# A change to a kernel

A Trainium2 kernel in Tile for eight cores. Each change is traced through the code before it is run; then its result is given, and at the end why.

## The inputs

From the reference program:

~~~python
kernel_name = 'mk_decoder_preln_d1_seqx_r4_d61a82'
~~~

The reference program's inputs, by name, type and shape, before any split over the cores:

~~~text
x: bfloat16 [8, 100, 256]
ctx_768: bfloat16 [8, 361, 192]
L0_attn_a_logit: bfloat16 [256]
L0_attn_W_dx: bfloat16 [272, 256]
L0_attn_b_dx: bfloat16 [256]
L0_attn_W_x: bfloat16 [272, 256]
L0_attn_b_x: bfloat16 [256]
L0_attn_W_gx: bfloat16 [256, 256]
L0_attn_b_gx: bfloat16 [256]
L0_attn_W_ga: bfloat16 [256, 256]
L0_attn_b_ga: bfloat16 [256]
L0_attn_W_o: bfloat16 [256, 256]
L0_attn_b_o: bfloat16 [256]
L0_xattn_Wq: bfloat16 [256, 256]
L0_xattn_bq: bfloat16 [256]
L0_xattn_Wk: bfloat16 [192, 256]
L0_xattn_bk: bfloat16 [256]
L0_xattn_Wv: bfloat16 [192, 256]
L0_xattn_bv: bfloat16 [256]
L0_xattn_Wo: bfloat16 [256, 256]
L0_xattn_bo: bfloat16 [256]
L0_ffn_Wg: bfloat16 [256, 8]
L0_ffn_bg: bfloat16 [8]
L0_ffn_W1: bfloat16 [8, 256, 1024]
L0_ffn_b1: bfloat16 [8, 1024]
L0_ffn_W2: bfloat16 [8, 1024, 256]
L0_ffn_b2: bfloat16 [8, 256]
~~~

## The kernel

This version passes the check below.

~~~python
import numpy as np
import ml_dtypes
import concourse.bass as bass
from concourse import mybir
AF = mybir.ActivationFunctionType
OP = mybir.AluOpType
AX = mybir.AxisListType
BF = mybir.dt.bfloat16
F32 = mybir.dt.float32
U32 = mybir.dt.uint32
T = 100
D = 256
KV = 361
DC = 192
ET = mybir.EngineType
H = 8
E = 8
F = 1024
CAP = 240
GROUPS = [list(range(8))]
def input_shard_spec():
    ax = ("core_a", "core_b", "hbm")
    return {"x": (ax, None, None), "ctx_768": (ax, None, None)}
def _consts():
    c = np.ones((18, T), np.float32)
    pos = np.arange(T)[:, None]
    div = np.exp(np.arange(0, 16, 2) * (-np.log(10000.0) / 16))
    pe = np.zeros((T, 16))
    pe[:, 0::2] = np.sin(pos * div)
    pe[:, 1::2] = np.cos(pos * div)
    c[0:16] = pe.T / 100.0
    return c.astype(ml_dtypes.bfloat16)
def _rank_masks():
    m = np.zeros((8, 8, T), np.float32)
    for p in range(8):
        m[p, :p, :] = 1.0
    return m.astype(ml_dtypes.bfloat16)
def kernel(tc, ins, outs):
    nc = tc.nc
    out = outs[0]
    w = {k.replace("L0_", ""): v for k, v in ins.items()}
    cst_d = nc.inline_tensor(_consts(), name="cst_tab")
    msk_d = nc.inline_tensor(_rank_masks(), name="msk_tab")
    order = tc.manual_schedule(engines={ET.PE, ET.Activation, ET.DVE, ET.SP, ET.Pool})
    with tc.sbuf_pool(name="sb", bufs=1) as sb, tc.psum_pool(name="ps", bufs=1) as pp, order:
        def S(shape, dt=BF, name=None):
            return sb.tile(shape, dt, name=name)
        def P(bank, shape, dt=F32, name=None, off=0):
            return pp.tile(shape, dt, name=name, offset=bank * 2048 + off)
        def mm(o, l, r, start, stop, **kw):
            return nc.tensor.matmul(o, l, r, start=start, stop=stop, **kw)
        def col(v):
            return v[:].rearrange("(a p) -> p a", p=128)
        def row(v):
            return v[:].rearrange("(a n) -> a n", a=1)
        zt = S([128, 512], BF, "zt")
        nc.vector.memset(zt[:], 0.0)
        wxa = S([128, 256], BF, "wxa")
        nc.vector.memset(wxa[:], 0.0)
        pet_t = S([128, T], BF, "pet")
        nc.vector.memset(pet_t[:], 0.0)
        pet = pet_t[:]
        wda = S([128, 256], BF, "wda")
        nc.vector.memset(wda[:], 0.0)
        brow = S([128, 776], BF, "brow")
        nc.vector.memset(brow[:], 0.0)
        vb1 = S([128, 128], BF, "vb1")
        nc.vector.memset(vb1[:], 0.0)
        b2 = S([128, D], BF, "b2")
        nc.vector.memset(b2[:], 0.0)
        ones_t = S([128, 128], BF, "ones")
        nc.vector.memset(ones_t[:], 1.0)
        ones = ones_t[:]
        eps = S([T, 1], F32, "eps")
        nc.vector.memset(eps[:], 1e-5)
        half = S([128, 1], F32, "half")
        nc.vector.memset(half[:], 0.5)
        ebase = S([128, 1], F32, "ebase")
        nc.vector.memset(ebase[:], float(np.exp(-1.0)))
        quart = S([128, 1], F32, "quart")
        nc.vector.memset(quart[:], 0.25)
        x_sb = S([T, D], BF, "x_sb")
        nc.sync.dma_start(out=x_sb[:], in_=w["x"][0])
        al = S([128, 2], BF, "al")
        nc.scalar.dma_start(out=al[:], in_=col(w["attn_a_logit"]))
        ident_t = S([128, 128], BF, "ident")
        nc.gpsimd.memset(ident_t[:], 1.0)
        nc.gpsimd.affine_select(out=ident_t[:], in_=ident_t[:], pattern=[[1, 128]], base=0,
                                channel_multiplier=-1, compare_op=OP.is_equal, fill=0.0)
        ident = ident_t[:]
        def load2(eng, name, rows, cols, p=128):
            t = S([p, rows // p, cols], BF, name + "_sb")
            eng.dma_start(out=t[:], in_=w[name][0:rows, :].rearrange("(a p) c -> p a c", p=p))
            return t
        W1 = [S([128, 2, F], BF, f"W1_{e}") for e in range(E)]
        W2 = [S([128, 8, D], BF, f"W2_{e}") for e in range(E)]
        paced = []
        def wload(o, i):
            d = nc.sync.dma_start(out=o, in_=i)
            if len(paced) >= 5:
                tc.add_manual_dep(d.ins, paced[-5].ins.name,
                                  mybir.DependencyInfo(mybir.DependencyClass.Sync, mybir.DependencyReason.DATA),
                                  reason="keep the DMA queues short")
            paced.append(d)
        def load_w1(e, qs=(0, 1)):
            for q in qs:
                wload(W1[e][:, :, q * 512:(q + 1) * 512],
                      w["ffn_W1"][e][:, q * 512:(q + 1) * 512].rearrange("(a p) f -> p a f", p=128))
        def load_w2(e):
            for q in range(2):
                wload(W2[e][:, q * 4:(q + 1) * 4, :],
                      w["ffn_W2"][e][q * 512:(q + 1) * 512, :].rearrange("(a p) d -> p a d", p=128))
        Wx = load2(nc.sync, "attn_W_x", 256, 256)
        Wgx = load2(nc.sync, "attn_W_gx", 256, 256)
        Wga = load2(nc.sync, "attn_W_ga", 256, 256)
        Wk = load2(nc.sync, "xattn_Wk", 192, 256, 96)
        load_w1(0, (0,))
        nc.sync.dma_start(out=brow[0:1, 0:256], in_=row(w["attn_b_gx"]))
        nc.sync.dma_start(out=brow[0:1, 256:512], in_=row(w["attn_b_ga"]))
        Wq = load2(nc.sync, "xattn_Wq", 256, 256)
        ctx = S([128, 3, DC], BF, "ctx")
        nc.sync.dma_start(out=ctx[:120, :, :], in_=w["ctx_768"][0, 0:360, :].rearrange("(p a) c -> p a c", a=3))
        Wdx = load2(nc.sync, "attn_W_dx", 256, 256)
        Wo_r = load2(nc.sync, "attn_W_o", 256, 256)
        Wv = load2(nc.sync, "xattn_Wv", 192, 256, 96)
        load_w1(0, (1,))
        nc.sync.dma_start(out=vb1[0:64, :], in_=w["ffn_b1"][:, :].rearrange("e (a p) -> (e a) p", p=128))
        Wg = load2(nc.sync, "ffn_Wg", 256, E)
        Wo = load2(nc.sync, "xattn_Wo", 256, 256)
        load_w2(0)
        nc.sync.dma_start(out=b2[0:E, :], in_=w["ffn_b2"][:, :])
        for e in range(1, E - 2):
            load_w1(e)
            load_w2(e)
        load_w1(E - 2)
        load_w1(E - 1)
        load_w2(E - 2)
        for lo, hi in ((0, 4), (4, 6), (6, 8)):
            wload(W2[E - 1][:, lo:hi, :], w["ffn_W2"][E - 1][lo * 128:hi * 128, :].rearrange("(a p) d -> p a d", p=128))
        nc.gpsimd.dma_start(out=pet_t[0:18, :], in_=cst_d[:])
        nc.gpsimd.dma_start(out=wxa[0:16, :], in_=w["attn_W_x"][256:272, :])
        nc.gpsimd.dma_start(out=wxa[16:17, :], in_=row(w["attn_b_x"]))
        wps = [P(7, [128, 512], F32, "warm_ps")]
        def warm(n, cols=512):
            for _ in range(n):
                mm(wps[-1][:, :cols], zt[:, :128], zt[:, :cols], True, True)
        def stats(src, nm):
            st = S([T, 6], F32, nm + "_st")
            nc.vector.bn_stats(st[:], src)
            mv = S([T, 2], F32, nm + "_mv")
            nc.vector.bn_aggr(mv[:], st[:])
            return mv
        def rstd_act(mv, nm):
            lv = S([T, 1], F32, nm + "_lv")
            nc.scalar.activation(lv[:], mv[:, 1:2], AF.Sqrt, bias=eps[:])
            rs = S([T, 1], F32, nm + "_rs")
            nc.vector.reciprocal(rs[:], lv[:])
            return rs
        def apply(src, mv, rs, nm):
            o = S([T, D], BF, nm)
            nc.vector.tensor_scalar(o[:], src, mv[:, 0:1], rs[:], OP.subtract, OP.mult)
            return o
        def transpose2(src, bank, nm, copy=nc.vector.tensor_copy):
            tp = P(bank, [128, 2, T], BF, nm + "_tp")
            for j in range(2):
                nc.tensor.transpose(tp[:, j, :], src[:, j * 128:(j + 1) * 128], ident[:T, :T])
            dst = S([128, 2, T], BF, nm + "_T")
            copy(dst[:], tp[:])
            return dst
        warm(7)
        mv1 = stats(x_sb[:], "ln1")
        eal = S([128, 2], F32, "eal")
        nc.gpsimd.tensor_tensor(eal[:], ebase[:].to_broadcast([128, 2]), al[:], OP.pow)
        nc.gpsimd.dma_start(out=ctx[120:121, 0, :], in_=w["ctx_768"][0, 360:361, :])
        rs1 = rstd_act(mv1, "ln1")
        xn1 = apply(x_sb[:], mv1, rs1, "xn1")
        aexph = S([128, 2], F32, "aexph")
        nc.vector.tensor_scalar(aexph[:], eal[:], 2.0, 2.0, OP.mult, OP.add)
        nc.vector.reciprocal(aexph[:], aexph[:])
        sx2 = S([128, 2], F32, "sx2")
        nc.vector.scalar_tensor_tensor(sx2[:], aexph[:], -4.0, aexph[:], OP.mult, OP.mult)
        xT1 = transpose2(xn1, 1, "x1")
        nc.vector.tensor_scalar(sx2[:], sx2[:], 1.0, 0.0, OP.add, OP.max)
        sxh = S([128, 2], F32, "sxh")
        nc.scalar.activation(sxh[:], sx2[:], AF.Sqrt)
        nc.gpsimd.dma_start(out=wda[0:16, :], in_=w["attn_W_dx"][256:272, :])
        nc.gpsimd.dma_start(out=wda[16:17, :], in_=row(w["attn_b_dx"]))
        nc.gpsimd.dma_start(out=wda[17:18, :], in_=row(w["attn_b_o"]))
        bqT = S([128, 2], BF, "bqT")
        nc.gpsimd.dma_start(out=bqT[:], in_=col(w["xattn_bq"]))
        bvT = S([128, 2], BF, "bvT")
        nc.gpsimd.dma_start(out=bvT[:], in_=col(w["xattn_bv"]))
        nc.gpsimd.dma_start(out=brow[0:1, 512:768], in_=row(w["xattn_bo"]))
        nc.gpsimd.dma_start(out=brow[0:1, 768:776], in_=row(w["ffn_bg"]))
        msk = S([128, T], BF, "msk")
        nc.gpsimd.memset(msk[:], 0.0)
        call = S([128, 16], BF, "call")
        nc.gpsimd.memset(call[:], 0.0)
        gsb = S([T, 128], BF, "gsb")
        nc.gpsimd.memset(gsb[:], 0.0)
        strict_t = S([T, T], BF, "strict")
        nc.gpsimd.memset(strict_t[:], 1.0)
        nc.gpsimd.affine_select(out=strict_t[:], in_=strict_t[:], pattern=[[1, T]], base=0,
                                channel_multiplier=-1, compare_op=OP.is_gt, fill=0.0)
        strict = strict_t[:]
        iota_e = S([T, E], U32, "iota_e")
        nc.gpsimd.iota(iota_e[:], pattern=[[1, E]], base=0, channel_multiplier=0)
        pid = nc.gpsimd.partition_id()
        spid = nc.sync.partition_id()
        warm(1, 256)
        xhp = P(2, [128, 2, T], F32, "xhp")
        for j in range(2):
            cs = slice(j * 128, (j + 1) * 128)
            mm(xhp[:, j, :], Wx[:, 0, cs], xT1[:, 0, :], True, False)
            mm(xhp[:, j, :], Wx[:, 1, cs], xT1[:, 1, :], False, False)
            mm(xhp[:, j, :], wxa[:, cs], pet, False, True)
        wkTp = P(6, [128, 2, DC], BF, "wkTp")
        for a in range(2):
            for b in range(2):
                nc.tensor.transpose(wkTp[:, b, a * 96:(a + 1) * 96], Wk[:, a, b * 128:(b + 1) * 128], ident[:96, :96])
        wkT = S([128, 2, DC], BF, "wkT")
        xh = S([128, 2, T], BF, "xh")
        nc.vector.tensor_tensor(xh[:], xhp[:], sxh[:].unsqueeze(2).to_broadcast([128, 2, T]), OP.mult)
        nc.vector.tensor_copy(wkT[:], wkTp[:])
        gp = P(3, [128, 4, T], F32, "gp")
        for g, Wt in enumerate((Wgx, Wga)):
            for j in range(2):
                o = gp[:, g * 2 + j, :]
                mm(o, Wt[:, 0, j * 128:(j + 1) * 128], xh[:, 0, :], True, False)
                mm(o, Wt[:, 1, j * 128:(j + 1) * 128], xh[:, 1, :], False, False)
                mm(o, brow[:, g * 256 + j * 128:g * 256 + (j + 1) * 128], ones[:, :T], False, True)
        wqTp = P(5, [128, 2, 256], BF, "wqTp")
        for a in range(2):
            for b in range(2):
                nc.tensor.transpose(wqTp[:, b, a * 128:(a + 1) * 128], Wq[:, a, b * 128:(b + 1) * 128], ident)
        wqT = S([128, 2, 256], BF, "wqT")
        nc.vector.tensor_copy(wqT[:], wqTp[:])
        Ap = P(0, [96, 2, 256], F32, "Ap")
        for a in range(2):
            for j in range(2):
                mm(Ap[:, a, :], wkT[:, j, a * 96:(a + 1) * 96], wqT[:, j, :], j == 0, j == 1)
        sc = float(1.0 / np.sqrt(32.0))
        Ahi = S([96, 2, 256], BF, "Ahi")
        Alo = S([96, 2, 256], BF, "Alo")
        th = S([128, 4, T], F32, "th")
        nc.scalar.activation(th[:], gp[:], AF.Tanh, scale=0.5)
        ag = S([128, 2, T], F32, "ag")
        nc.vector.scalar_tensor_tensor(ag[:], th[:, 2:4, :], 1.0, aexph[:].unsqueeze(2).to_broadcast([128, 2, T]), OP.add, OP.mult)
        a2 = S([128, 2, T], F32, "a2")
        nc.vector.tensor_tensor(a2[:], ag[:], ag[:], OP.mult)
        om = S([128, 2, T], F32, "om")
        nc.scalar.activation(om[:], a2[:], AF.Sqrt, bias=quart[:], scale=-0.25)
        xg = S([128, 2, T], F32, "xg")
        nc.vector.scalar_tensor_tensor(xg[:], th[:, 0:2, :], 1.0, xh[:], OP.add, OP.mult)
        nc.vector.tensor_scalar(Ahi[:], Ap[:], sc, None, OP.mult)
        rows, offs, slot = (120, 120, 121), (0, 120, 240), (1, 2, 0)
        cTp = P(6, [96, 2, 384], BF, "cTp")
        for a in range(2):
            for t in range(3):
                n = rows[t]
                nc.tensor.transpose(cTp[:, a, offs[t]:offs[t] + n], ctx[:n, slot[t], a * 96:(a + 1) * 96], ident[:n, :n])
        cT = S([96, 2, KV], BF, "cT")
        ap_ = P(4, [T, D], F32, "attn_ps")
        mm(ap_[:], xT1[:, 0, :], Wdx[:, 0, :], True, False)
        mm(ap_[:], xT1[:, 1, :], Wdx[:, 1, :], False, False)
        wvTp = P(2, [128, 2, DC], BF, "wvTp")
        for a in range(2):
            for b in range(2):
                nc.tensor.transpose(wvTp[:, b, a * 96:(a + 1) * 96], Wv[:, a, b * 128:(b + 1) * 128], ident[:96, :96])
        nc.vector.tensor_tensor(xg[:], om[:], xg[:], OP.mult)
        As = S([96, 2, 256], F32, "As")
        nc.scalar.mul(As[:], Ap[:], sc)
        nc.gpsimd.tensor_tensor(Alo[:], As[:], Ahi[:], OP.subtract)
        nc.gpsimd.dma_start(out=msk[0:8, :], in_=msk_d[bass.ds(pid, 1), :, :].rearrange("a r t -> (a r) t"))
        identf = S([128, 128], F32, "identf")
        nc.gpsimd.tensor_copy(identf[:], ident)
        nc.scalar.copy(cT[:], cTp[:, :, 0:KV])
        wps.append(P(1, [128, 512], F32, "warm1"))
        warm(3)
        hs = S([128, 2, T], BF, "hs")
        for j in range(2):
            nc.vector.tensor_tensor_scan(hs[:, j, :], ag[:, j, :], xg[:, j, :], 0.0, OP.mult, OP.add)
        Mhi = S([128, 2, KV], BF, "Mhi")
        Mlo = S([128, 2, KV], BF, "Mlo")
        mps = [P(5 + j, [128, KV], F32, f"mp{j}") for j in range(2)]
        def m_part(A, first, last):
            for j in range(2):
                for a in range(2):
                    mm(mps[j][:], A[:, a, j * 128:(j + 1) * 128], cT[:, a, :], first and a == 0, last and a == 1)
        mm(ap_[:], pet, wda[:], False, False)
        mm(ap_[:], hs[:, 0, :], Wo_r[:, 0, :], False, False)
        mm(ap_[:], hs[:, 1, :], Wo_r[:, 1, :], False, True)
        m_part(Ahi, True, False)
        wvT = S([128, 2, DC], BF, "wvT")
        nc.vector.tensor_copy(wvT[:], wvTp[:])
        m_part(Alo, False, True)
        up = P(7, [96, 2], F32, "up")
        for a in range(2):
            for j in range(2):
                mm(up[:, a:a + 1], wkT[:, j, a * 96:(a + 1) * 96], bqT[:, j:j + 1], j == 0, j == 1)
        Bp = P(2, [96, 2, 256], F32, "Bp")
        for a in range(2):
            for j in range(2):
                mm(Bp[:, a, :], wvT[:, j, a * 96:(a + 1) * 96], Wo[:, j, :], j == 0, j == 1)
        x1 = S([T, D], F32, "x1")
        nc.vector.scalar_tensor_tensor(x1[:], ap_[:], 0.5, x_sb[:], OP.mult, OP.add)
        mv2 = stats(x1[:], "ln2")
        def mlo(j):
            nc.vector.tensor_tensor(Mlo[:, j, :], mps[j][:], Mhi[:, j, :], OP.subtract)
        lv2 = S([T, 1], F32, "lv2")
        nc.scalar.activation(lv2[:], mv2[:, 1:2], AF.Sqrt, bias=eps[:])
        nc.scalar.copy(Mhi[:, 0, :], mps[0][:])
        nc.scalar.copy(Mhi[:, 1, :], mps[1][:])
        u = S([96, 2], BF, "u")
        nc.scalar.mul(u[:], up[:], sc)
        rs2 = S([T, 1], F32, "rs2")
        nc.vector.reciprocal(rs2[:], lv2[:])
        xn2 = apply(x1[:], mv2, rs2, "xn2")
        mlo(0)
        xT2 = transpose2(xn2, 1, "x2")
        Bm = S([96, 2, 256], BF, "Bm")
        nc.scalar.copy(Bm[:, 0, :], Bp[:, 0, :])
        mlo(1)
        nc.vector.tensor_copy(Bm[:, 1, :], Bp[:, 1, :])
        sp = P(3, [T, KV], F32, "sp")
        for a in range(2):
            mm(sp[:], u[:, a:a + 1].to_broadcast([96, T]), cT[:, a, :], a == 0, False)
        for m in (Mhi, Mlo):
            for j in range(2):
                mm(sp[:], xT2[:, j, :], m[:, j, :], False, m is Mlo and j == 1)
        VW = S([128, 3, D], BF, "VW")
        vps = [P(5, [128, 2, D], F32, "vp01"), P(6, [128, D], F32, "vp2")]
        for t in range(3):
            n = rows[t]
            o = vps[0][:n, t, :] if t < 2 else vps[1][:n, :]
            for a in range(2):
                mm(o, cT[:, a, offs[t]:offs[t] + n], Bm[:, a, :], a == 0, a == 1)
        bop = P(4, [T, D], F32, "bop")
        mm(bop[:], ones[:, :T], brow[:, 512:768], True, False)
        for j in range(2):
            mm(bop[:], bvT[:, j:j + 1].to_broadcast([128, T]), Wo[:, j, :], False, j == 1)
        wps.append(P(2, [128, 512], F32, "warm2"))
        nmax = S([T, 1], F32, "nmax")
        nc.vector.tensor_reduce(nmax[:], sp[:], AX.X, OP.max, negate=True)
        pr = S([T, KV], BF, "pr")
        ssum = S([T, 2], F32, "ssum")
        nc.scalar.activation(pr[:, 0:240], sp[:, 0:240], AF.Exp, bias=nmax[:], accum_out=ssum[:, 0:1])
        nc.scalar.activation(pr[:, 240:KV], sp[:, 240:KV], AF.Exp, bias=nmax[:], accum_out=ssum[:, 1:2])
        nc.vector.tensor_copy(VW[:120, 0:2, :], vps[0][:120])
        x1b = S([T, D], F32, "x1b")
        nc.vector.tensor_tensor(x1b[:], bop[:], x1[:], OP.add)
        nc.scalar.copy(VW[:121, 2, :], vps[1][:121, :])
        pTps = [P(1, [128, 2, T], BF, "pTp01"), P(3, [128, T], BF, "pTp2")]
        pT = S([128, 3, T], BF, "pT")
        for t in range(3):
            n = rows[t]
            nc.tensor.transpose(pTps[0][:n, t, :] if t < 2 else pTps[1][:n, :], pr[:, offs[t]:offs[t] + n], ident[:T, :T])
        b1p = P(0, [128, 128], BF, "b1p")
        nc.tensor.transpose(b1p[:], vb1[:], ident)
        rp = P(7, [128, 2, 8], F32, "rp")
        mm(rp[:, 0, :], ones, Wg[:, 0, :], True, False)
        mm(rp[:, 0, :], ones, Wg[:, 1, :], False, True)
        mm(rp[:T, 1, :], ones[:, :T], brow[:, 768:776], True, True)
        nc.vector.tensor_copy(pT[:120, 0:2, :], pTps[0][:120])
        nc.vector.tensor_copy(pT[:121, 2, :], pTps[1][:121, :])
        rsum = S([T, 1], F32, "rsum")
        nc.vector.tensor_reduce(rsum[:], ssum[:], AX.X, OP.add)
        nc.vector.reciprocal(rsum[:], rsum[:])
        warm(1, 256)
        op_ = P(5, [T, D], F32, "xo_ps")
        for t in range(3):
            n = rows[t]
            mm(op_[:], pT[:n, t, :], VW[:n, t, :], t == 0, t == 2)
        warm(2)
        x2 = S([T, D], F32, "x2")
        nc.vector.scalar_tensor_tensor(x2[:], op_[:], rsum[:], x1b[:], OP.mult, OP.add)
        mv3 = stats(x2[:], "ln3")
        b1 = S([128, 64], F32, "b1")
        nc.vector.tensor_copy(b1[:], b1p[:, 0:64])
        Wgc = S([128, 2, E], F32, "Wgc")
        nc.vector.scalar_tensor_tensor(Wgc[:], rp[:, 0:1, :].to_broadcast([128, 2, E]), -1.0 / D, Wg[:], OP.mult, OP.add)
        bgb = S([T, E], F32, "bgb")
        nc.vector.tensor_copy(bgb[:], rp[:T, 1, :])
        x2tp = P(3, [128, 2, T], F32, "x2tp")
        for j in range(2):
            nc.tensor.transpose(x2tp[:, j, :], x2[:, j * 128:(j + 1) * 128], identf[:T, :T])
        wps.append(P(7, [128, 512], F32, "warm3"))
        warm(2)
        rs3 = rstd_act(mv3, "ln3")
        x2T = S([128, 2, T], F32, "x2T")
        nc.scalar.copy(x2T[:], x2tp[:])
        xn3 = apply(x2[:], mv3, rs3, "xn3")
        xT3 = transpose2(xn3, 1, "x3")
        lp = P(0, [T, E], F32, "lp")
        for j in range(2):
            mm(lp[:], x2T[:, j, :], Wgc[:, j, :], j == 0, j == 1)
        lg = S([T, E], F32, "lg")
        nc.vector.scalar_tensor_tensor(lg[:], lp[:], rs3[:], bgb[:], OP.mult, OP.add)
        top = S([T, 8], F32, "top")
        nc.vector.max(top[:], lg[:])
        oh = S([T, 2, E], BF, "oh")
        idx = S([T, 8], U32, "idx")
        nc.vector.max_index(idx[:], top[:], lg[:])
        ohf = oh[:].rearrange("t k e -> t (k e)")
        dl = S([T, 1], F32, "dl")
        nc.vector.tensor_tensor(dl[:], top[:, 0:1], top[:, 1:2], OP.subtract)
        nc.vector.tensor_tensor(oh[:], iota_e[:].unsqueeze(1).to_broadcast([T, 2, E]),
                                idx[:, 0:2].unsqueeze(2).to_broadcast([T, 2, E]), OP.is_equal)
        hps, hhs = {}, {}
        def w1(e):
            hps[e] = [P(4 + 2 * (e % 2) + b, [128, 4, T], F32, f"hp{e}_{b}") for b in range(2)]
            for f in range(8):
                o = hps[e][f // 4][:, f % 4, :]
                for j in range(2):
                    mm(o, W1[e][:, j, f * 128:(f + 1) * 128], xT3[:, j, :], j == 0, j == 1)
        def gelu(e):
            hh = S([128, 8, T], BF, f"h{e}")
            hhs[e] = hh
            z = S([128, 4, T], F32, f"z{e}")
            nc.vector.tensor_tensor(z[:], hps[e][1][:], b1[:, e * 8 + 4:e * 8 + 8].unsqueeze(2).to_broadcast([128, 4, T]), OP.add)
            for f in range(4):
                nc.scalar.activation(hh[:, f, :], hps[e][0][:, f, :], AF.Gelu_apprx_tanh, bias=b1[:, e * 8 + f:e * 8 + f + 1])
            nc.scalar.activation(hh[:, 4:8, :], z[:], AF.Gelu_apprx_tanh)
        yA = [P(1 + j, [128, 4, T], F32, f"yA{j}") for j in range(2)]
        yB = P(3, [128, 2, 2, T], F32, "yB")
        def w2t(e):
            for q in range(2) if e < 4 else (slice(0, 8),):
                fs = range(4 * q, 4 * q + 4) if e < 4 else range(8)
                for j in range(2):
                    o = yA[j][:, e, :] if e < 4 else yB[:, e - 4, j, :]
                    for f in fs:
                        mm(o, W2[e][:, f, j * 128:(j + 1) * 128], hhs[e][:, f, :], f == 0, f == 7)
        def w2n(e, y, lo, hi):
            for f in range(lo, hi):
                mm(y[:], hhs[e][:, f, :], W2[e][:, f, :], f == 0, f == 7)
        w1(0)
        gelu(0)
        cp = P(0, [128, 16], F32, "cp")
        mm(cp[:], ones[:T, :], ohf, True, True)
        cmine = S([1, 16], BF, "cmine")
        nc.vector.tensor_copy(cmine[:], cp[0:1, :])
        with tc.collective(replica_groups=GROUPS, shared_outs=[call[:]], sems=1) as cc:
            (recv,) = cc.sems
            inc = cc.remote_dma_broadcast_einops(call[0:8, :], cmine[:], remote_sem=recv, repeat="R p f -> S (R p) f")
            cc.wait_inc(recv, inc, acquire=[call[:]])
        w1(1)
        gelu(1)
        thg = S([T, 1], F32, "thg")
        nc.scalar.activation(thg[:], dl[:], AF.Tanh, scale=0.5)
        gv = S([T, 2], F32, "gv")
        nc.vector.tensor_scalar(gv[:, 0:1], thg[:], 0.5, 0.5, OP.mult, OP.add)
        nc.vector.tensor_scalar(gv[:, 1:2], thg[:], -0.5, 0.5, OP.mult, OP.add)
        ohg = S([T, 2, E], F32, "ohg")
        nc.vector.tensor_tensor(ohg[:], oh[:], gv[:].unsqueeze(2).to_broadcast([T, 2, E]), OP.mult)
        w2t(0)
        w1(2)
        gelu(2)
        w2t(1)
        w1(3)
        gelu(3)
        pos = P(0, [T, 2, E], F32, "pos")
        posf = pos[:].rearrange("t k e -> t (k e)")
        mm(posf, strict, ohf, True, False)
        mm(posf, msk[:], call[:], False, False)
        mm(pos[:, 1, :], ones[:, :T], call[:, 0:8], False, True)
        gk = S([T, 2, E], F32, "gk")
        nc.vector.scalar_tensor_tensor(gk[:], pos[:], float(CAP) - 0.5, ohg[:], OP.is_lt, OP.mult)
        gs = S([T, E], F32, "gs")
        nc.vector.tensor_tensor(gs[:], gk[:, 0, :], gk[:, 1, :], OP.add)
        nc.vector.tensor_copy(gsb[:, 0:E], gs[:])
        w2t(2)
        gB = S([128, E, T], F32, "gB")
        gbps = []
        def gate_copy(i):
            gbp, lo, hi = gbps[i]
            nc.vector.tensor_copy(gB[:, lo:hi, :], gbp[:, 0:hi - lo, :])
        def gate_rows(bank, lo, hi):
            gbp = P(bank, [128, 4, T], F32, f"gbp{lo}")
            for e in range(lo, hi):
                mm(gbp[:, e - lo, :], gsb[:, e:e + 1].to_broadcast([T, 128]), ident[:T, :T], True, True)
            gbps.append((gbp, lo, hi))
        accT = S([128, 2, T], F32, "accT")
        def yacc(q):
            t = S([128, 2, 2, T], F32, f"yt{q}")
            es = slice(2 * q, 2 * q + 2)
            if q < 2:
                for j in range(2):
                    nc.vector.tensor_tensor(t[:, :, j, :], yA[j][:, es, :], gB[:, es, :], OP.mult)
            else:
                nc.vector.tensor_tensor(t[:], yB[:], gB[:, es, :].unsqueeze(2).to_broadcast([128, 2, 2, T]), OP.mult)
            if q == 0:
                nc.gpsimd.tensor_tensor(accT[:], t[:, 0, :, :], t[:, 1, :, :], OP.add)
                return
            if q == 2:
                nc.vector.tensor_tensor(t[:, 0, :, :], t[:, 0, :, :], t[:, 1, :, :], OP.add)
            nc.gpsimd.tensor_tensor(accT[:], accT[:], t[:, 0, :, :], OP.add)
            if q == 1:
                nc.gpsimd.tensor_tensor(accT[:], accT[:], t[:, 1, :, :], OP.add)
        w1(4)
        gate_rows(0, 0, 4)
        gate_rows(3, 4, 6)
        gTp = gbps[1][0][:, 2, :]
        mm(gTp, gsb[:], ident[:T, :T], True, True)
        gT = S([128, T], BF, "gT")
        gelu(4)
        gate_copy(0)
        gate_copy(1)
        nc.vector.tensor_copy(gT[:], gTp)
        w2t(3)
        w1(5)
        gelu(5)
        yacc(0)
        yacc(1)
        w2t(4)
        w1(6)
        gelu(6)
        acc = S([T, D], F32, "acc")
        bp = P(0, [T, D], F32, "bp")
        mm(bp[:], gT[:], b2[:], True, True)
        w2t(5)
        yacc(2)
        nc.vector.tensor_tensor(acc[:], bp[:], x2[:], OP.add)
        w1(7)
        gelu(7)
        y6 = P(1, [T, D], F32, "y6")
        w2n(6, y6, 0, 8)
        acc6 = S([T, D], F32, "acc6")
        nc.vector.scalar_tensor_tensor(acc6[:], y6[:], gs[:, 6:7], acc[:], OP.mult, OP.add)
        y7 = [P(2, [T, 128], F32, "y7a"), P(4, [T, 128], F32, "y7b")]
        def w2h(j, lo, hi):
            for f in range(lo, hi):
                mm(y7[j][:], hhs[7][:, f, :], W2[7][:, f, j * 128:(j + 1) * 128], f == 0, f == 7)
        w2h(0, 0, 4)
        acp = P(0, [T, 2, 128], F32, "acp")
        for j in range(2):
            nc.tensor.transpose(acp[:, j, :], accT[:, j, :], identf[:])
        w2h(1, 0, 4)
        w2h(0, 4, 8)
        w2h(1, 4, 8)
        accb = S([T, D], F32, "accb")
        nc.vector.tensor_tensor(accb[:], acp[:].rearrange("t a c -> t (a c)"), acc6[:], OP.add)
        fin = S([T, D], BF, "fin")
        for j in range(2):
            js = slice(j * 128, (j + 1) * 128)
            nc.vector.scalar_tensor_tensor(fin[:, js], y7[j][:], gs[:, 7:8], accb[:, js], OP.mult, OP.add)
        every = S([T, 8, D], BF, "every")
        cuts = (slice(0, 36), slice(36, 70), slice(70, T))
        with tc.collective(replica_groups=GROUPS, shared_outs=[every[:]], sems=3) as cc:
            incs = [cc.remote_dma_broadcast_einops(every[c, :, :], fin[c, :], remote_sem=sem, repeat="R p f -> S p R f")
                    for c, sem in zip(cuts, cc.sems)]
            for c, sem, inc in zip(cuts, cc.sems, incs):
                cc.wait_inc(sem, inc, acquire=[every[c, :, :]])
        with tc.If(spid == 0):
            for c in cuts:
                nc.sync.dma_start(out=out[:, c, :].rearrange("b t d -> t b d"), in_=every[c, :, :])
~~~

## The check

Each version is built for the chip and then run in the instruction-level simulator with its race detector on. The run must end, and the outputs must be finite and agree with the reference within bounds. A version can fail by a data race, a semaphore race, a deadlock, NaN or inf, wrong values, a read of memory that it has not written, or a refusal by the build. The simulator fills memory that was never written with NaN and refuses most reads of bytes that still belong to an earlier tile. Tile gives a tile its slot at its first write; tiles of one tag take their slots in the order in which the code first writes them, while other ready work may be reordered; a deadlock over slots is found when the kernel is built.

## Change 1, to the kernel above

~~~diff
--- before.py
+++ after.py
@@ -151,10 +151,8 @@
             nc.vector.bn_aggr(mv[:], st[:])
             return mv
         def rstd_act(mv, nm):
-            lv = S([T, 1], F32, nm + "_lv")
-            nc.scalar.activation(lv[:], mv[:, 1:2], AF.Sqrt, bias=eps[:])
             rs = S([T, 1], F32, nm + "_rs")
-            nc.vector.reciprocal(rs[:], lv[:])
+            nc.gpsimd.tensor_scalar(rs[:], mv[:, 1:2], 1e-5, -0.5, OP.add, OP.pow)
             return rs
         def apply(src, mv, rs, nm):
             o = S([T, D], BF, nm)
~~~

### Trace

1. The diff has one hunk, inside `rstd_act`. It drops the tile `lv` (`ln1_lv`, `ln3_lv`), the ScalarE `Sqrt` with `bias=eps[:]`, and the VectorE `reciprocal`. It adds one GpSimd `tensor_scalar` that reads `mv[:, 1:2]` and writes `rs` ([100, 1] F32, SBUF). Callers are `rs1 = rstd_act(mv1, "ln1")` and `rs3 = rstd_act(mv3, "ln3")`; ln2 has its own code. No PSUM bank, explicit semaphore or pool tag is added.

2. Is the arithmetic the same? The old value was 1/sqrt(var + 1e-5), with `eps` set to 1e-5. The new one takes op0 `OP.add` with 1e-5, then op1 `OP.pow` with -0.5, giving (var + 1e-5)^-0.5. The argument order matches `nc.vector.tensor_scalar(aexph[:], eal[:], 2.0, 2.0, OP.mult, OP.add)`: out, in, scalar1, scalar2, op0, op1. The variance is non-negative up to rounding, so the base stays positive and no NaN arises. `mv[:, 1:2]` is the variance column, the one the old code took.

3. Are the operands legal on GpSimd? The Trainium skill's PSUM page bars GpSimd from PSUM. `mv` comes from `S([T, 2], F32, nm + "_mv")` and `rs` from `S([T, 1], F32, nm + "_rs")`, both SBUF, both starting at partition 0, with 100 partitions and fp32. Column 1 of `mv` is 4 bytes in, which is fp32-aligned. The kernel already issues `OP.pow` on this engine in `nc.gpsimd.tensor_tensor(eal[:], ...)`. That is the tensor form, not the scalar form; the Trainium skill does not say which ALU ops the scalar form takes there. This leaves a small risk of refusal, with nothing printed that points to one.

4. Who writes before each read, ln1? `bn_aggr(mv[:], st[:])` on VectorE writes `mv1`; GpSimd then reads it and writes `ln1_rs`; `apply` on VectorE reads `rs[:]` as a pointer scalar. Both edges now cross engines. They run through tracked tiles, outside any critical section, so Tile emits the waits. Both pointer scalars in `apply` remain F32, as the shared-dtype rule needs.

5. Could the fixed order deadlock? `manual_schedule` lists all five engines, so Pool follows the code order: `ident_t` work, the `pet_t` and `wxa` DMAs, `eal`, the `ctx[120:121]` DMA, then `rs1`, then the `wda` DMAs. `rs1` needs only `mv1`, which VectorE makes from `x_sb`, loaded on SP. VectorE order is `mv1`, `apply`, then `aexph`, which needs `eal`; `eal` sits ahead of `rs1` on Pool and needs only `ebase` and `al`. Every dependency points backwards in the written order, so no cycle forms.

6. For ln3, Pool's preceding compute is `identf`, long before. `rs3` waits for `mv3`, which depends on `x2`, PE's `op_` and earlier VectorE work. None of that waits on a Pool instruction after `rs3`. The first collective is written later, after `w1(0)`, and needs `cmine`, which itself descends from `rs3` through `lg`. No later Pool work is needed by `mv3`.

7. Can the Q7 cores race? GpSimd instructions are not a barrier between cores when one reads partitions another core wrote. The new instruction reads what VectorE wrote, partition for partition, and no GpSimd instruction reads `rs`. The neighbours touch `ctx` and `wda` at ln1, other bytes. No stale path remains.

8. What loses a producer? `lv` is read nowhere outside the removed lines; `lv2` is a separate tile. `eps` still has a reader, `nc.scalar.activation(lv2[:], ...)`. ScalarE loses two activations, so `nc.scalar.copy(x2T[:], x2tp[:])` may start sooner, but it reads `x2tp` in bank 3 behind PE's transposes and that dependency is tracked; the warm matmuls there write bank 7. No bank overlap appears.

9. Do numbers move enough to matter? `rs3` scales `lp` before `bgb` is added, so top-2 choice could shift only on near ties. A power in fp32 should be at least as close to the reference as a table `Sqrt` plus reciprocal. SBUF use shrinks by two small tiles.

10. The riskiest new access is GpSimd's write of `rs` read by `apply` on VectorE; it closes through `S([T, 1], F32, nm + "_rs")` being an ordinary tracked tile. The residual doubt is the scalar form of `OP.pow` on GpSimd, softened by the `eal` line. The forecast is a pass.

Verdict before the run: it passes the check (chance of passing: 88 in 100).

### Result

The version was refused by the build.

~~~text
AssertionError: tensor_scalar on nc.gpsimd: op0=add and op1=pow must each be one of bypass, add, subtract, mult, max, min, is_equal, is_gt, is_ge, is_le, is_lt, the Pool engine's TENSOR_SCALAR op set (neuron-cc: NCC_IXCG966 "Instruction engine check failed (Pool)"; a bit-vector op pair is a Vector-engine-only form there, NCC_IBIR766). not_equal and the bit-vector ops run on nc.vector.tensor_scalar; divide, pow, mod and abs_max on neither engine's tensor_scalar
~~~

## Trying a fix

The build refuses `nc.gpsimd.tensor_scalar(rs[:], mv[:, 1:2], 1e-5, -0.5, OP.add, OP.pow)`: op0=add is in the Pool engine's set for this form, op1=pow is not. The message rules `pow` out of `nc.vector.tensor_scalar` too. That one added line in `rstd_act` set the fault off, at its first call, for ln1; the ln3 call shares it. Step 3 only held this as a doubt. To keep the change's aim, the repair has to supply (var + 1e-5)^-0.5 on GpSimd in a form that takes `pow`. `nc.gpsimd.tensor_tensor(eal[:], ...)` with `OP.pow` builds in the passing kernel, so a `tensor_tensor` add of `eps` followed by a `tensor_tensor` pow keeps the aim. The exponent needs a tile of -0.5. No other line gives `pow` to a `tensor_scalar`.

~~~diff
--- before.py
+++ after.py
@@ -76,4 +76,6 @@
         half = S([128, 1], F32, "half")
         nc.vector.memset(half[:], 0.5)
+        nhalf = S([T, 1], F32, "nhalf")
+        nc.vector.memset(nhalf[:], -0.5)
         ebase = S([128, 1], F32, "ebase")
         nc.vector.memset(ebase[:], float(np.exp(-1.0)))
@@ -153,5 +155,7 @@
         def rstd_act(mv, nm):
             rs = S([T, 1], F32, nm + "_rs")
-            nc.gpsimd.tensor_scalar(rs[:], mv[:, 1:2], 1e-5, -0.5, OP.add, OP.pow)
+            ve = S([T, 1], F32, nm + "_ve")
+            nc.gpsimd.tensor_tensor(ve[:], mv[:, 1:2], eps[:], OP.add)
+            nc.gpsimd.tensor_tensor(rs[:], ve[:], nhalf[:], OP.pow)
             return rs
         def apply(src, mv, rs, nm):
~~~

Both new instructions use the form that `eal` already uses, with SBUF fp32 operands of 100 partitions starting at partition 0. Each core reads only partitions it wrote itself, and Tile tracks `ve`. `eps` and `nhalf` are set early on VectorE, so the fixed order still has no cycle. The new tiles hold 4 bytes per partition each. A small risk remains in the accuracy of `pow` and in near ties of the top-2 choice. Chance of passing: 93 in 100.

The patched version passed the check.

The pass confirms that GpSimd takes `OP.pow` as `tensor_tensor` at both calls; the patched version was not run on a chip. The patch cures the fault and keeps the change's move, giving up only its single instruction. The accuracy of `pow` is shown only within the check's bounds. "Each core reads only partitions it wrote itself" holds for `ve` alone: VectorE wrote `mv`, `eps` and `nhalf`.

## Why change 1 failed

The rule that decides the case comes from the builder's message: each instruction form has its own op set on an engine, and both ops of a `tensor_scalar` have to be in it. Before the change, `rstd_act` used a ScalarE `Sqrt` and a VectorE `reciprocal`, so no power was asked of a `tensor_scalar`. The kernel's one `OP.pow`, in `eal`, was in the tensor form. Shapes, memory and arithmetic play no part.

On a chip. The build refuses this version, so no program exists and nothing reaches a chip.

The trace in hindsight. Step 3 went wrong. It asked the right question, noted that `OP.pow` is used on GpSimd in "the tensor form, not the scalar form", and then closed on "a small risk of refusal, with nothing printed that points to one". It gave too much weight to an ALU op being accepted in `tensor_tensor` on the same engine. Step 10 repeats this by calling the doubt "softened by the `eal` line"; that line is evidence about `tensor_tensor` alone.

The printed code offered a hint, not a proof: the original kernel has one pow, in a `tensor_tensor`, and none in a `tensor_scalar`. The op set itself is known from the builder.

Steps 4 to 6, on producers and order, agree with the pass of the patched version, which keeps both calls on Pool. Step 9's claim that pow is at least as close as the table `Sqrt` was not measured; the pass shows only that the outputs stay within the bounds.

To carry over. When a change writes or moves arithmetic into a `tensor_scalar`, check each of its ops against the op set of that form on that engine; by the builder's message, `pow` is in neither GpSimd's nor VectorE's. An op accepted in `tensor_tensor` on the same engine does not show that `tensor_scalar` takes it.
